# Causal attention block followed by a top-2 routed mixture of experts

A Trainium2 kernel in Tile, and a series of changes to it. Each change is traced through the code, then its result is given.

Eight batches are split into units of four heads. In unit `u` the kernel computes the score maxima of `u` (`maxima_tiles`) beside the exponentials and weighted values of `u - 1` (`values_tiles`), over twelve steps `k` with two pairs of heads each. Other work (layer norms, projections, output projection, routing) is written as generators that `pump` advances between pairs, spending a credit for PE, DVE and ACT; `finish_all` drains them at the end of each batch but the last, and once more after the loop. Under `manual_schedule` PE, Activation, DVE and Pool keep the order in which the code issues instructions, while Tile adds the waits and hands out slots of the tagged pools. Routing scatters tokens by expert into DRAM; afterwards the experts run over 256-token tiles, and the two chosen results per token are gathered, weighted, normalized and added.

## The inputs

The reference program's inputs, by name, type and shape:

~~~text
L0_attn_x: float32 [8, 1024, 256]
L0_attn_Wq: float32 [256, 256]
L0_attn_Wk: float32 [256, 256]
L0_attn_Wv: float32 [256, 256]
L0_attn_Wo: float32 [256, 256]
L0_ffn_router_weight: float32 [8, 256]
L0_ffn_router_bias: float32 [8]
L0_ffn_gate_up_proj: float32 [8, 256, 1024]
L0_ffn_gate_up_bias: float32 [8, 1024]
L0_ffn_down_proj: float32 [8, 512, 256]
L0_ffn_down_bias: float32 [8, 256]
~~~

## The kernel

This version passes the check below.

~~~python
import itertools
from collections import deque
from contextlib import ExitStack
import concourse.bass as bass
import concourse.tile as tile
from concourse import mybir
from concourse.bass import ds, ts
from concourse.masks import make_identity
from concourse._compat import with_exitstack
F32 = mybir.dt.float32
AF = mybir.ActivationFunctionType
ALU = mybir.AluOpType
AX = mybir.AxisListType
PSUM = bass.MemoryType.PSUM
P = 128
EPS = 1e-5
NEG = -3.0e38
ALPHA = 1.702
LIMIT = 7.0
def lockstep(*gens):
    live = list(gens)
    while live:
        for g in list(live):
            if next(g, "end") == "end":
                live.remove(g)
@with_exitstack
def attn_moe_kernel(
    ctx: ExitStack,
    tc: tile.TileContext,
    x: bass.AP,
    wq: bass.AP,
    wk: bass.AP,
    wv: bass.AP,
    wo: bass.AP,
    router_w: bass.AP,
    router_b: bass.AP,
    gate_up: bass.AP,
    gate_up_b: bass.AP,
    down: bass.AP,
    down_b: bass.AP,
    out: bass.AP,
):
    nc = tc.nc
    B, S, D = x.shape
    H = 16
    DH = D // H
    HS = 32
    HG = P // HS
    NG = H // HG
    VS = DH + 1
    KT = D // P
    NB = S // P
    QC = 512
    NC = S // QC
    E = router_w.shape[0]
    FF = down.shape[1]
    FT = FF // P
    TB = 512
    NT = B * S // TB
    NTB = TB // P
    I32 = mybir.dt.int32
    TOPK = 2
    TS = 256
    TN = TS // P
    R = B * S + TS
    ROWS = E * R + TS
    NTILES = (B * S * TOPK - E) // TS + E
    const = ctx.enter_context(tc.tile_pool(name="const", bufs=1))
    small = ctx.enter_context(tc.tile_pool(name="small", bufs=4))
    dram = ctx.enter_context(tc.tile_pool(name="dram", bufs=1, space=bass.MemoryType.DRAM))
    x1_dram = [
        dram.tile([P, NTB, D], F32, tag=f"x1d{t}", name=f"x1d{t}") for t in range(NT)
    ]
    xs_dram = dram.tile([ROWS, D], F32, name="xsd")
    ys_dram = dram.tile([NTILES * TS, D], F32, name="ysd")
    bias_dram = dram.tile([E, P, 2 * FT + D], F32, name="biasd")
    x_t = x.rearrange("b (t n p) d -> (b t) p n d", p=P, n=NTB)
    out_t = out.rearrange("b (t n p) d -> (b t) p n d", p=P, n=NTB)
    ident = const.tile([P, P], F32, name="ident")
    make_identity(nc, ident)
    nhalf = const.tile([P, NTB], F32, name="nhalf")
    nc.gpsimd.memset(nhalf, -0.5)
    cmask = const.tile([P, QC], F32, name="cmask")
    nc.gpsimd.memset(cmask, 0.0)
    nc.gpsimd.affine_select(
        out=cmask[:, QC - P :], in_=cmask[:, QC - P :], compare_op=ALU.is_ge, fill=NEG,
        base=0, pattern=[[-1, P]], channel_multiplier=1,
    )
    lower = const.tile([P, NTB, E, E], F32, name="lower")
    nc.gpsimd.memset(lower, 1.0)
    nc.gpsimd.affine_select(
        out=lower, in_=lower, compare_op=ALU.is_gt, fill=0.0,
        base=0, pattern=[[0, NTB], [1, E], [-1, E]], channel_multiplier=0,
    )
    upper = const.tile([P, NTB, E, E], F32, name="upper")
    nc.gpsimd.memset(upper, 1.0)
    nc.gpsimd.affine_select(
        out=upper, in_=upper, compare_op=ALU.is_gt, fill=0.0,
        base=0, pattern=[[0, NTB], [-1, E], [1, E]], channel_multiplier=0,
    )
    before = const.tile([P, P], F32, name="before")
    nc.gpsimd.memset(before, 1.0)
    nc.gpsimd.affine_select(
        out=before, in_=before, compare_op=ALU.is_gt, fill=0.0,
        base=0, pattern=[[1, P]], channel_multiplier=-1,
    )
    ones = const.tile([P, P], F32, name="ones")
    nc.gpsimd.memset(ones, 1.0)
    region = const.tile([P, NTB, E], F32, name="region")
    nc.gpsimd.iota(
        region, pattern=[[0, NTB], [R, E]], base=0, channel_multiplier=0,
        allow_small_or_imprecise_dtypes=True,
    )
    zeros = const.tile([P, TN, D], F32, name="zeros")
    nc.gpsimd.memset(zeros, 0.0)
    wT = {
        name: const.tile([P, KT, D], F32, name=f"w{name}T") for name in ("q", "k", "v", "o")
    }
    rwT = const.tile([P, KT, E], F32, name="rwT")
    rbias = const.tile([P, NTB, E], F32, name="rbias")
    slots = const.tile([P, NT, TOPK, NTB], I32, name="slots")
    is_r = const.tile([P, NT, TOPK, NTB, E], F32, name="is_r")
    chosen_w = const.tile([P, NT, TOPK, NTB], F32, name="chosen_w")
    count = const.tile([P, E], F32, name="count")
    nc.gpsimd.memset(count, 0.0)
    attn = ExitStack()
    xp = attn.enter_context(tc.tile_pool(name="xload", bufs=3))
    def load_x(b):
        xt = xp.tile([P, NB, D], F32, tag="x", name=f"x_{b}")
        for t in range(NB // NTB):
            nc.sync.dma_start(out=xt[:, ts(t, NTB), :], in_=x_t[b * (NB // NTB) + t])
        return xt
    xs = {0: load_x(0)}
    with tc.tile_pool(name="wprep", bufs=2) as wp, tc.tile_pool(
        name="wprep_ps", bufs=2, space=PSUM
    ) as wps:
        for name, w in (("q", wq), ("k", wk), ("v", wv), ("o", wo)):
            wr = wp.tile([P, KT, D], F32, tag="wr")
            nc.sync.dma_start(out=wr, in_=w.rearrange("(t p) i -> p t i", p=P))
            for kt in range(KT):
                ps = wps.tile([P, KT, P], F32, tag="wps")
                for ot in range(KT):
                    nc.tensor.transpose(ps[:, ot, :], wr[:, ot, ts(kt, P)], ident)
                psf = ps.rearrange("p t o -> p (t o)")
                if name == "q":
                    nc.scalar.activation(wT[name][:, kt, :], psf, AF.Copy, scale=DH**-0.5)
                else:
                    nc.vector.tensor_copy(wT[name][:, kt, :], psf)
        rwr = wp.tile([E, D], F32, tag="rwr")
        nc.sync.dma_start(out=rwr, in_=router_w)
        ps = wps.tile([P, KT, E], F32, tag="wps")
        for kt in range(KT):
            nc.tensor.transpose(ps[:, kt, :], rwr[:, ts(kt, P)], ident[:E, :E])
        nc.vector.tensor_copy(rwT, ps)
        gubr = wp.tile([E * 2 * FT, P], F32, tag="gubr")
        nc.sync.dma_start(out=gubr, in_=gate_up_b.rearrange("e (c p) -> (e c) p", p=P))
        ps = wps.tile([P, E * 2 * FT], F32, tag="wps")
        nc.tensor.transpose(ps, gubr, ident[: E * 2 * FT, : E * 2 * FT])
        bias = wp.tile([P, E, 2 * FT + D], F32, tag="bias")
        nc.vector.tensor_copy(bias[:, :, : 2 * FT], ps.rearrange("p (e c) -> p e c", e=E))
        nc.vector.tensor_scalar(
            bias[:, :, FT : 2 * FT], bias[:, :, FT : 2 * FT], 1.0, None, ALU.add
        )
        for e in range(E):
            nc.sync.dma_start(
                out=bias[:, e, 2 * FT :], in_=down_b[e].partition_broadcast(P)
            )
        nc.sync.dma_start(out=bias_dram.rearrange("e p c -> p e c"), in_=bias)
        for n in range(NTB):
            nc.sync.dma_start(out=rbias[:, n, :], in_=router_b.partition_broadcast(P))
    def ln_steps(src, nb):
        st = small.tile([P, NTB, 6], F32, tag="st", name="st")
        mv = small.tile([P, NTB, 2], F32, tag="mv", name="mv")
        for n in range(nb):
            nc.vector.bn_stats(st[:, n, :], src[:, n, :])
            nc.vector.bn_aggr(mv[:, n, :], st[:, n, :])
            yield 0, 0.6, 0
        ve = small.tile([P, NTB], F32, tag="ve", name="ve")
        nc.vector.tensor_scalar(
            ve[:, :nb], mv[:, :nb, 1:2].rearrange("p n c -> p (n c)"), EPS, None, ALU.add
        )
        rstd = small.tile([P, NTB], F32, tag="rstd", name="rstd")
        nc.gpsimd.tensor_tensor(rstd[:, :nb], ve[:, :nb], nhalf[:, :nb], ALU.pow)
        yield 0, 0.3, 0
        return mv, rstd
    def ln_stats(src, nb):
        steps = ln_steps(src, nb)
        while True:
            try:
                next(steps)
            except StopIteration as end:
                return end.value
    def ln_apply(dst, src, mv, rstd, n):
        nc.vector.tensor_scalar(
            dst, src, mv[:, n, 0:1], rstd[:, n : n + 1], ALU.subtract, ALU.mult
        )
    with attn:
        ap1 = attn.enter_context(tc.tile_pool(name="attn1", bufs=1))
        ap2 = attn.enter_context(tc.tile_pool(name="attn2", bufs=2))
        ptp = attn.enter_context(tc.tile_pool(name="pt", bufs=3))
        ps_a = attn.enter_context(tc.tile_pool(name="ps_a", bufs=3, space=PSUM))
        ps_b = attn.enter_context(tc.tile_pool(name="ps_b", bufs=4, space=PSUM))
        ps_v = attn.enter_context(tc.tile_pool(name="ps_v", bufs=1, space=PSUM))
        NU = 3
        vps, qPs, kPs = [], [], []
        uns, xnTs = {}, {}
        for i in range(2):
            vp = ap1.tile([P, NB, H * VS + HS - VS], F32, name=f"vpad{i}")
            nc.gpsimd.memset(vp, 1.0)
            vps.append(vp)
        for i in range(NU):
            qPs.append(ap1.tile([P, S], F32, name=f"qP{i}"))
            kp = ap1.tile([P, S], F32, name=f"kP{i}")
            nc.gpsimd.memset(kp, 1.0)
            kPs.append(kp)
        def prep(b):
            xt = xs[b]
            xnT = ap1.tile([P, KT, S], F32, tag="xnT", name=f"xnT_{b}")
            xnTs[b] = xnT
            for t in range(NB // NTB):
                mv, rstd = yield from ln_steps(xt[:, ts(t, NTB), :], NTB)
                xn = ap2.tile([P, NTB, D], F32, tag="xn", name=f"xn_{b}_{t}")
                for n in range(NTB):
                    ln_apply(xn[:, n, :], xt[:, t * NTB + n, :], mv, rstd, n)
                    yield 0, 0.45, 0
                for kt in range(KT):
                    ps = ps_b.tile([P, NTB, P], F32, tag="b", name=f"xps_{b}_{t}_{kt}")
                    for n in range(NTB):
                        nc.tensor.transpose(ps[:, n, :], xn[:, n, ts(kt, P)], ident)
                    nc.scalar.copy(xnT[:, kt, ts(t, TB)], ps.rearrange("p n c -> p (n c)"))
                    yield 0.5, 0, 0.6
            for n2 in range(NB // 2):
                ps = ps_b.tile([P, 2, D], F32, tag="b", name=f"vps_{b}_{n2}")
                for k in range(2):
                    for kt in range(KT):
                        nc.tensor.matmul(
                            ps[:, k, :], lhsT=xnT[:, kt, ts(2 * n2 + k, P)], rhs=wT["v"][:, kt, :],
                            start=(kt == 0), stop=(kt == KT - 1),
                        )
                nc.scalar.copy(
                    vps[b % 2][:, ts(n2, 2), : H * VS].rearrange(
                        "p n (h c) -> p n h c", c=VS
                    )[:, :, :, :DH],
                    ps.rearrange("p n (h d) -> p n h d", d=DH),
                )
                yield 1.75, 0, 0.6
        def project(b):
            for g2 in range(NG // 2):
                for name in ("q", "k"):
                    un = ap1.tile([P, S], F32, tag=f"un{name}{g2}", name=f"un{name}_{b}_{g2}")
                    uns[b, g2, name] = un
                    for c in range(NC):
                        ps = ps_b.tile([P, QC], F32, tag="b", name=f"pj{name}_{b}_{g2}_{c}")
                        for kt in range(KT):
                            nc.tensor.matmul(
                                ps, lhsT=wT[name][:, kt, ts(g2, P)], rhs=xnTs[b][:, kt, ts(c, QC)],
                                start=(kt == 0), stop=(kt == KT - 1),
                            )
                        nc.scalar.copy(un[:, ts(c, QC)], ps)
                        yield 1.75, 0, 0.6
        def spread(u):
            b, g = divmod(u, NG)
            for name, dsts in (("q", qPs), ("k", kPs)):
                for hh in range(HG):
                    nc.sync.dma_start(
                        out=dsts[u % NU][ds(hh * HS, DH), :],
                        in_=uns[b, g // 2, name][ds((g % 2 * HG + hh) * DH, DH), :],
                    )
        A_TILES, B_TILES = [], []
        for c in reversed(range(NC)):
            i0, n = c * QC // P, QC // P
            A_TILES += [(i0 + i, cc, QC) for cc in range(c) for i in range(n)]
            A_TILES += [(i0 + i, c, (i + 1) * P) for i in reversed(range(n))]
            B_TILES += [(c, j, max(0, (j - i0) * P)) for j in range(i0 + n)]
        def maxima_tiles(u):
            b, g = divmod(u, NG)
            qP, kP = qPs[u % NU], kPs[u % NU]
            mx = ap2.tile([P, HG, NB, NC], F32, tag="mx", name=f"mx_{u}")
            nc.gpsimd.memset(mx, NEG)
            def rows(c):
                n = QC // P
                nm = ap2.tile([P, HG, n], F32, tag="nm", name=f"nm_{u}_{c}")
                nc.vector.tensor_reduce(nm, mx[:, :, ts(c, n), :], AX.X, ALU.max, negate=True)
                yield 0, 0.2, 0
                ps = ps_b.tile([HG * n, P], F32, tag="b", name=f"nmps_{u}_{c}")
                nc.tensor.transpose(ps, nm.rearrange("p h i -> p (h i)"), ident)
                nmT = ap2.tile([HG * n, P], F32, tag="nmT", name=f"nmT_{u}_{c}")
                nc.vector.tensor_copy(nmT, ps)
                for hh in range(HG):
                    nc.sync.dma_start(
                        out=qP[hh * HS + DH : hh * HS + DH + 1, ts(c, QC)].rearrange(
                            "o (i q) -> o i q", q=P
                        ),
                        in_=nmT[ts(hh, n), :],
                    )
                yield 0.1, 0.3, 0
            left = {c: sum(i * P // QC == c for i, _, _ in A_TILES) for c in range(NC)}
            def head(k, hh):
                i, c, w = A_TILES[k]
                r = ds(hh * HS, DH)
                ps = ps_a.tile([P, QC], F32, tag="a", name=f"sa_{u}_{k}_{hh}")
                def scores():
                    nc.tensor.matmul(
                        ps[:, :w], lhsT=qP[r, ts(i, P)], rhs=kP[r, ds(c * QC, w)],
                        start=True, stop=True,
                    )
                def reduce():
                    m = mx[:, hh, i, c : c + 1]
                    if c == i * P // QC:
                        nc.vector.tensor_tensor_reduce(
                            out=ps[:, :w], in0=ps[:, :w], in1=cmask[:, QC - w :],
                            scale=1.0, scalar=NEG, op0=ALU.add, op1=ALU.max, accum_out=m,
                        )
                    else:
                        nc.vector.tensor_reduce(m, ps[:, :w], AX.X, ALU.max)
                return scores, reduce
            def done(k):
                c = A_TILES[k][0] * P // QC
                left[c] -= 1
                if not left[c]:
                    urgent.append(rows(c))
            return head, done
        def values_tiles(u):
            b, g = divmod(u, NG)
            qP, kP, vp = qPs[u % NU], kPs[u % NU], vps[b % 2]
            state = {}
            def head(k, hh):
                c, j, off = B_TILES[k]
                if k not in state:
                    state[k] = ptp.tile([P, HG, QC], F32, tag="pT", name=f"pT_{u}_{k}")
                pT = state[k]
                r = ds(hh * HS, VS)
                ps = ps_b.tile([P, QC], F32, tag="b", name=f"sb_{u}_{k}_{hh}")
                def scores():
                    nc.tensor.matmul(
                        ps[:, off:], lhsT=kP[r, ts(j, P)], rhs=qP[r, ds(c * QC + off, QC - off)],
                        start=True, stop=True,
                    )
                def exps():
                    nc.scalar.activation(pT[:, hh, off:], ps[:, off:], AF.Exp)
                return scores, exps
            def masked(k):
                c, j, off = B_TILES[k]
                if j * P >= c * QC:
                    d = state[k][:, :, off : off + P]
                    nc.gpsimd.affine_select(
                        out=d, in_=d, compare_op=ALU.is_ge, fill=0.0,
                        base=0, pattern=[[0, HG], [1, P]], channel_multiplier=-1,
                    )
            def weighted(k):
                c, j, off = B_TILES[k]
                last = j == (c + 1) * QC // P - 1
                if j == 0:
                    state["av"] = ps_v.tile([P, QC], F32, tag="v", name=f"av_{u}_{c}")
                av, pT = state["av"], state.pop(k)
                for hh in range(HG):
                    nc.tensor.matmul(
                        av[ds(hh * HS, HS), off:],
                        lhsT=vp[:, j, ds((g * HG + hh) * VS, HS)],
                        rhs=pT[:, hh, off:],
                        start=(j == 0), stop=last,
                    )
                if last:
                    avs = ap2.tile([P, QC], F32, tag="avs", name=f"avs_{u}_{c}")
                    nc.scalar.copy(avs, av)
                    urgent.append(normalize(u, c, avs))
            return head, masked, weighted
        a_toks = {}
        def normalize(u, c, avs):
            b, g = divmod(u, NG)
            n = QC // P
            if (b, c) not in a_toks:
                a_toks[b, c] = ap2.tile([P, n, H, DH], F32, tag=f"atok{c}", name=f"atok_{b}_{c}")
            a = a_toks[b, c]
            ps = ps_b.tile([P, n, P], F32, tag="b", name=f"avt_{u}_{c}")
            for i in range(n):
                nc.tensor.transpose(ps[:, i, :], avs[:, ts(i, P)], ident)
            ph = ps.rearrange("p i (h r) -> p i h r", r=HS)
            rec = ap2.tile([P, n, HG], F32, tag="rec", name=f"rec_{u}_{c}")
            nc.vector.reciprocal(rec, ph[:, :, :, DH : DH + 1].rearrange("p i h o -> p i (h o)"))
            nc.vector.tensor_tensor(
                a[:, :, ts(g, HG), :], ph[:, :, :, :DH],
                rec.unsqueeze(3).to_broadcast([P, n, HG, DH]), ALU.mult,
            )
            if g == NG - 1:
                back.append(finish(b, c))
            yield 0.5, 0.65, 0
        def finish(b, c):
            a = a_toks.pop((b, c)).rearrange("p n h d -> p n (h d)")
            aT = ap2.tile([P, KT, QC], F32, tag="aT", name=f"aT_{b}_{c}")
            for kt in range(KT):
                ps = ps_b.tile([P, NTB, P], F32, tag="b", name=f"aps_{b}_{c}_{kt}")
                for n in range(NTB):
                    nc.tensor.transpose(ps[:, n, :], a[:, n, ts(kt, P)], ident)
                nc.scalar.copy(aT[:, kt, :], ps.rearrange("p n q -> p (n q)"))
                yield 0.5, 0, 0.6
            y = ap2.tile([P, NTB, D], F32, tag="y", name=f"y_{b}_{c}")
            for n2 in range(NTB // 2):
                ps = ps_b.tile([P, 2, D], F32, tag="b", name=f"yps_{b}_{c}_{n2}")
                for k in range(2):
                    for kt in range(KT):
                        nc.tensor.matmul(
                            ps[:, k, :], lhsT=aT[:, kt, ts(n2 * 2 + k, P)], rhs=wT["o"][:, kt, :],
                            start=(kt == 0), stop=(kt == KT - 1),
                        )
                nc.scalar.copy(y[:, ts(n2, 2), :], ps)
                yield 1.75, 0, 0.6
            mv, rstd = yield from ln_steps(y, NTB)
            for n in range(NTB):
                ln_apply(y[:, n, :], y[:, n, :], mv, rstd, n)
                nc.gpsimd.tensor_tensor(y[:, n, :], y[:, n, :], xs[b][:, c * NTB + n, :], ALU.add)
                yield 0, 0.45, 0
            nc.sync.dma_start(out=x1_dram[b * NC + c], in_=y)
            yield from route(b * NC + c, y)
        def route(t, x1):
            mv, rstd = yield from ln_steps(x1, NTB)
            xn = ap2.tile([P, NTB, D], F32, tag="xn2", name=f"xn2_{t}")
            for n in range(NTB):
                ln_apply(xn[:, n, :], x1[:, n, :], mv, rstd, n)
                yield 0, 0.45, 0
            xT = ap1.tile([P, KT, TB], F32, tag="xT", name=f"xT_{t}")
            for kt in range(KT):
                ps = ps_b.tile([P, NTB, P], F32, tag="b", name=f"x2ps_{t}_{kt}")
                for n in range(NTB):
                    nc.tensor.transpose(ps[:, n, :], xn[:, n, ts(kt, P)], ident)
                nc.scalar.copy(xT[:, kt, :], ps.rearrange("p n c -> p (n c)"))
                yield 0.5, 0, 0.6
            lps = ps_b.tile([P, NTB, E], F32, tag="b", name=f"lps_{t}")
            for n in range(NTB):
                for kt in range(KT):
                    nc.tensor.matmul(
                        lps[:, n, :], lhsT=xT[:, kt, ts(n, P)], rhs=rwT[:, kt, :],
                        start=(kt == 0), stop=(kt == KT - 1),
                    )
            lg = ap2.tile([P, NTB, E], F32, tag="lg", name=f"lg_{t}")
            nc.vector.tensor_tensor(lg, lps, rbias, ALU.add)
            yield 0.9, 0.2, 0
            mx = small.tile([P, NTB], F32, tag="lmx", name="lmx")
            nc.vector.tensor_reduce(mx, lg, AX.X, ALU.max)
            nc.vector.tensor_tensor(
                lg, lg, mx.unsqueeze(2).to_broadcast([P, NTB, E]), ALU.subtract
            )
            sc = ap2.tile([P, NTB, E], F32, tag="sc", name=f"sc_{t}")
            nc.scalar.activation(
                sc.rearrange("p n e -> p (n e)"), lg.rearrange("p n e -> p (n e)"), AF.Exp
            )
            yield 0, 0.4, 0.2
            sm = small.tile([P, NTB], F32, tag="lsm", name="lsm")
            nc.vector.tensor_reduce(sm, sc, AX.X, ALU.add)
            nc.vector.reciprocal(sm, sm)
            nc.vector.tensor_tensor(
                sc, sc, sm.unsqueeze(2).to_broadcast([P, NTB, E]), ALU.mult
            )
            yield 0, 0.5, 0
            rank = ap2.tile([P, NTB, E], F32, tag="rank", name=f"rank_{t}")
            s_j = sc.unsqueeze(2).to_broadcast([P, NTB, E, E])
            s_e = sc.unsqueeze(3).to_broadcast([P, NTB, E, E])
            gt = ap1.tile([P, NTB, E, E], F32, tag="gt", name=f"gt_{t}")
            ge = ap1.tile([P, NTB, E, E], F32, tag="ge", name=f"ge_{t}")
            nc.vector.tensor_tensor(gt, s_j, s_e, ALU.is_gt)
            nc.vector.tensor_tensor(ge, s_j, s_e, ALU.is_ge)
            yield 0, 0.8, 0
            nc.vector.tensor_tensor(gt, gt, upper, ALU.mult)
            nc.vector.tensor_tensor(ge, ge, lower, ALU.mult)
            yield 0, 0.8, 0
            nc.vector.tensor_tensor(ge, ge, gt, ALU.add)
            nc.vector.tensor_reduce(rank, ge, AX.X, ALU.add)
            yield 0, 0.8, 0
            chosen = ap2.tile([P, NTB, E], F32, tag="chosen", name=f"chosen_{t}")
            for r in range(TOPK):
                nc.vector.tensor_scalar(is_r[:, t, r], rank, float(r), None, ALU.is_equal)
            nc.vector.tensor_scalar(chosen, rank, float(TOPK), None, ALU.is_lt)
            cps = ps_b.tile([P, 2, NTB, E], F32, tag="b", name=f"cps_{t}")
            for k, m in enumerate((before, ones)):
                nc.tensor.matmul(
                    cps[:, k].rearrange("p n e -> p (n e)"), lhsT=m,
                    rhs=chosen.rearrange("p n e -> p (n e)"), start=True, stop=True,
                )
            yield 0.2, 0.5, 0
            slot = ap2.tile([P, NTB, E], F32, tag="slot", name=f"slot_{t}")
            nc.vector.tensor_tensor(slot, cps[:, 0], region, ALU.add)
            for n in range(NTB):
                nc.vector.tensor_tensor(slot[:, n, :], slot[:, n, :], count, ALU.add)
                nc.vector.tensor_tensor(count, count, cps[:, 1, n, :], ALU.add)
                yield 0, 0.4, 0
            for of, dst in ((slot, slots), (sc, chosen_w)):
                pick = ap2.tile([P, TOPK, NTB, E], F32, tag="pick", name=f"pick_{t}")
                nc.vector.tensor_tensor(
                    pick, is_r[:, t], of.unsqueeze(1).to_broadcast([P, TOPK, NTB, E]), ALU.mult
                )
                if dst is slots:
                    sf = ap2.tile([P, TOPK, NTB], F32, tag="sf", name=f"sf_{t}")
                    nc.vector.tensor_reduce(sf, pick, AX.X, ALU.add)
                    nc.vector.tensor_copy(slots[:, t], sf)
                else:
                    nc.vector.tensor_reduce(chosen_w[:, t], pick, AX.X, ALU.add)
                yield 0, 0.6, 0
            for n in range(NTB):
                for r in range(TOPK):
                    nc.gpsimd.indirect_dma_start(
                        out=xs_dram[:, :],
                        out_offset=bass.IndirectOffsetOnAxis(ap=slots[:, t, r, n : n + 1], axis=0),
                        in_=xn[:, n, :], in_offset=None,
                    )
                    yield 0, 0.1, 0
        urgent, back = deque(), deque()
        credit = [0.0, 0.0, 0.0]
        def pump(*us):
            for i, more in enumerate(us):
                credit[i] = min(credit[i] + more, 1.0)
            while (urgent or back) and min(credit) >= 0:
                jobs = urgent or back
                cost = next(jobs[0], None)
                if cost is None:
                    jobs.popleft()
                else:
                    for i, c in enumerate(cost):
                        credit[i] -= c
        def finish_all():
            while urgent or back:
                jobs = urgent or back
                if next(jobs[0], None) is None:
                    jobs.popleft()
        K = len(A_TILES)
        DELAY = 2
        engines = mybir.EngineType
        with tc.manual_schedule(
            engines={engines.PE, engines.Activation, engines.DVE, engines.Pool}
        ):
            for _ in itertools.chain(prep(0), project(0)):
                pass
            spread(0)
            second, late = None, deque()
            for u in range(B * NG + 1):
                first = None
                if u < B * NG:
                    b, g = divmod(u, NG)
                    if b + 1 < B and g == 1:
                        xs[b + 1] = load_x(b + 1)
                        back.append(prep(b + 1))
                    if g < NG - 1:
                        spread(u + 1)
                    if b + 1 < B and g == 2:
                        back.append(project(b + 1))
                    first = maxima_tiles(u)
                for k in range(K):
                    for pair in range(2):
                        heads = []
                        for i in range(2):
                            if first:
                                heads.append(first[0](k, 2 * pair + i))
                            if second:
                                heads.append(second[0](k, 2 * (1 - pair) + i))
                        for scores, _ in reversed(heads):
                            scores()
                        for _, use in heads:
                            use()
                        if not pair and (len(late) > DELAY - 1 or (late and not second)):
                            f, kk = late.popleft()
                            f(kk)
                        if pair:
                            if first:
                                first[1](k)
                            if second:
                                second[1](k)
                                late.append((second[2], k))
                        pump(0.45, 0.4, 0.6)
                if u < B * NG and g == NG - 1 and b + 1 < B:
                    finish_all()
                    spread(u + 1)
                second = values_tiles(u) if first else None
            while late:
                f, kk = late.popleft()
                f(kk)
            finish_all()
    m1 = ctx.enter_context(tc.tile_pool(name="moe1", bufs=1))
    m2 = ctx.enter_context(tc.tile_pool(name="moe2", bufs=2))
    m3 = ctx.enter_context(tc.tile_pool(name="moe3", bufs=3))
    ps_gu = ctx.enter_context(tc.tile_pool(name="ps_gu", bufs=4, space=PSUM))
    ps_dn = ctx.enter_context(tc.tile_pool(name="ps_dn", bufs=2, space=PSUM))
    ps_x = ctx.enter_context(tc.tile_pool(name="ps_x", bufs=2, space=PSUM))
    cnt = m1.tile([P, E], I32, name="cnt")
    nc.vector.tensor_scalar(cnt, count, float(TS - 1), None, ALU.add)
    nc.vector.tensor_scalar(cnt, cnt, TS.bit_length() - 1, None, ALU.logical_shift_right)
    ntile = m1.tile([P, E], F32, name="ntile")
    nc.vector.tensor_copy(ntile, cnt)
    ends = m1.tile([P, E], F32, name="ends")
    nc.vector.tensor_copy(ends, ntile)
    for e in range(1, E):
        nc.vector.tensor_tensor(
            ends[:, e : e + 1], ends[:, e - 1 : e], ntile[:, e : e + 1], ALU.add
        )
    step = m1.tile([P, E], F32, name="step")
    nc.vector.tensor_scalar(step, ntile, float(-TS), float(R), ALU.mult, ALU.add)
    itile = m1.tile([P, NTILES, E], F32, name="itile")
    nc.gpsimd.iota(
        itile, pattern=[[1, NTILES], [0, E]], base=0, channel_multiplier=0,
        allow_small_or_imprecise_dtypes=True,
    )
    past = m1.tile([P, NTILES, E], F32, name="past")
    nc.vector.tensor_tensor(
        past, itile, ends.unsqueeze(1).to_broadcast([P, NTILES, E]), ALU.is_ge
    )
    tab = m1.tile([P, 2, NTILES], F32, name="tab")
    nc.vector.tensor_reduce(tab[:, 0], past, AX.X, ALU.add)
    nc.vector.tensor_scalar(tab[:, 0], tab[:, 0], float(E - 1), None, ALU.min)
    nc.vector.tensor_tensor(
        past, past, step.unsqueeze(1).to_broadcast([P, NTILES, E]), ALU.mult
    )
    nc.vector.tensor_reduce(tab[:, 1], past, AX.X, ALU.add)
    nc.vector.scalar_tensor_tensor(
        tab[:, 1], itile[:, :, 0], float(TS), tab[:, 1], ALU.mult, ALU.add
    )
    nc.vector.tensor_scalar(tab[:, 1], tab[:, 1], float(E * R), None, ALU.min)
    itab = m1.tile([P, 2, NTILES], I32, name="itab")
    nc.vector.tensor_copy(itab, tab)
    shift = m1.tile([P, E], F32, name="shift")
    nc.vector.tensor_tensor(shift, ends, ntile, ALU.subtract)
    nc.vector.tensor_scalar(shift, shift, float(TS), None, ALU.mult)
    nc.vector.tensor_tensor(shift, shift, region[:, 0, :], ALU.subtract)
    nr = NT * TOPK * NTB
    moved = m1.tile([P, nr, E], F32, name="moved")
    nc.vector.tensor_tensor(
        moved, is_r.rearrange("p t r n e -> p (t r n) e"),
        shift.unsqueeze(1).to_broadcast([P, nr, E]), ALU.mult,
    )
    places = m1.tile([P, nr], F32, name="places")
    nc.vector.tensor_reduce(places, moved, AX.X, ALU.add)
    nc.vector.tensor_tensor(
        places, places, slots.rearrange("p t r n -> p (t r n)"), ALU.add
    )
    yslots = m1.tile([P, NT, TOPK, NTB], I32, name="yslots")
    nc.vector.tensor_copy(yslots.rearrange("p t r n -> p (t r n)"), places)
    tail = m1.tile([P, E], F32, name="tail")
    nc.vector.tensor_tensor(tail, count, region[:, 0, :], ALU.add)
    itail = m1.tile([P, E], I32, name="itail")
    nc.vector.tensor_copy(itail, tail)
    def loaded(ap, most):
        return nc.values_load(
            ap, engines=[mybir.EngineType.SP], min_val=0, max_val=most,
            skip_runtime_bounds_check_because="tables made on the chip from counts of tokens",
        )
    def rows(dram_tile, at):
        return dram_tile[ds(at, TS), :].rearrange("(n p) d -> p n d", p=P)
    nc.sync.dma_start(out=rows(xs_dram, E * R), in_=zeros)
    for e in range(E):
        at = loaded(itail[0:1, e : e + 1], E * R)
        nc.sync.dma_start(out=rows(xs_dram, at), in_=zeros)
    def load_tile(i):
        e = loaded(itab[0:1, 0, i : i + 1], E - 1)
        at = loaded(itab[0:1, 1, i : i + 1], E * R)
        xs_sb = m3.tile([P, TN, D], F32, tag="xs", name=f"xs_{i}")
        nc.sync.dma_start(out=xs_sb, in_=rows(xs_dram, at))
        wg = m3.tile([P, KT, 2 * FF], F32, tag="wg", name=f"wg_{i}")
        nc.sync.dma_start(
            out=wg, in_=gate_up[ds(e, 1), :, :].rearrange("o (t p) f -> p (o t) f", p=P)
        )
        bs = m3.tile([P, 2 * FT + D], F32, tag="bs", name=f"bs_{i}")
        nc.sync.dma_start(
            out=bs, in_=bias_dram[ds(e, 1), :, :].rearrange("o p c -> p (o c)")
        )
        wd = m3.tile([P, FT, D], F32, tag="wd", name=f"wd_{i}")
        nc.sync.dma_start(
            out=wd, in_=down[ds(e, 1), :, :].rearrange("o (t p) d -> p (o t) d", p=P)
        )
        return xs_sb, wg, bs, wd
    def turned(i, xs_sb):
        ps = ps_x.tile([P, KT, TS], F32, tag="x", name=f"xtps_{i}")
        for kt in range(KT):
            for n in range(TN):
                nc.tensor.transpose(ps[:, kt, ts(n, P)], xs_sb[:, n, ts(kt, P)], ident)
        xT = m2.tile([P, KT, TS], F32, tag="xsT", name=f"xsT_{i}")
        nc.scalar.copy(xT, ps)
        return xT
    def hidden(i, xT, wg, bs, act):
        for f in range(FT):
            ps = ps_gu.tile([P, 2, TS], F32, tag="gu", name=f"gu_{i}_{f}")
            for half in range(2):
                for kt in range(KT):
                    nc.tensor.matmul(
                        ps[:, half, :],
                        lhsT=wg[:, kt, ds(half * FF + f * P, P)],
                        rhs=xT[:, kt, :],
                        start=(kt == 0), stop=(kt == KT - 1),
                    )
            gt = m3.tile([P, TS], F32, tag="gate", name=f"gate_{i}_{f}")
            nc.vector.tensor_scalar(
                gt, ps[:, 0, :], bs[:, f : f + 1], LIMIT, ALU.add, ALU.min
            )
            sg = m3.tile([P, TS], F32, tag="sig", name=f"sig_{i}_{f}")
            nc.scalar.activation(sg, gt, AF.Sigmoid, scale=ALPHA)
            up = m3.tile([P, TS], F32, tag="up", name=f"up_{i}_{f}")
            nc.vector.tensor_scalar(
                up, ps[:, 1, :], bs[:, FT + f : FT + f + 1], LIMIT + 1.0, ALU.add, ALU.min
            )
            nc.gpsimd.tensor_tensor(sg, sg, gt, ALU.mult)
            nc.vector.scalar_tensor_tensor(
                act[:, f, :], up, 1.0 - LIMIT, sg, ALU.max, ALU.mult
            )
            yield
    def lower_half(i, act, wd, bs):
        ps = ps_dn.tile([P, TN, D], F32, tag="dn", name=f"dn_{i}")
        for n in range(TN):
            for f in range(FT):
                nc.tensor.matmul(
                    ps[:, n, :], lhsT=act[:, f, ts(n, P)], rhs=wd[:, f, :],
                    start=(f == 0), stop=(f == FT - 1),
                )
            yield
        y = m2.tile([P, TN, D], F32, tag="ys", name=f"ys_{i}")
        nc.vector.tensor_tensor(
            y, ps, bs[:, 2 * FT :].unsqueeze(1).to_broadcast([P, TN, D]), ALU.add
        )
        nc.sync.dma_start(out=rows(ys_dram, i * TS), in_=y)
        yield
    AHEAD = 2
    loads = {i: load_tile(i) for i in range(AHEAD)}
    xTs = {0: turned(0, loads[0][0])}
    behind = None
    for i in range(NTILES):
        if i + AHEAD < NTILES:
            loads[i + AHEAD] = load_tile(i + AHEAD)
        _, wg, bs, wd = loads.pop(i)
        act = m2.tile([P, FT, TS], F32, tag="act", name=f"act_{i}")
        streams = [hidden(i, xTs.pop(i), wg, bs, act)]
        if behind is not None:
            streams.append(behind)
        lockstep(*streams)
        if i + 1 < NTILES:
            xTs[i + 1] = turned(i + 1, loads[i + 1][0])
        behind = lower_half(i, act, wd, bs)
    lockstep(behind)
    def load_both(t):
        x1 = m3.tile([P, NTB, D], F32, tag="x1", name=f"x1_{t}")
        nc.sync.dma_start(out=x1, in_=x1_dram[t])
        yy = m3.tile([P, TOPK, NTB, D], F32, tag="yy", name=f"yy_{t}")
        for n in range(NTB):
            for r in range(TOPK):
                nc.gpsimd.indirect_dma_start(
                    out=yy[:, r, n, :], out_offset=None, in_=ys_dram[:, :],
                    in_offset=bass.IndirectOffsetOnAxis(ap=yslots[:, t, r, n : n + 1], axis=0),
                )
        return x1, yy
    both = {t: load_both(t) for t in range(2)}
    for t in range(NT):
        if t + 2 < NT:
            both[t + 2] = load_both(t + 2)
        x1, yy = both.pop(t)
        acc = m2.tile([P, NTB, D], F32, tag="acc", name=f"acc_{t}")
        for n in range(NTB):
            nc.scalar.activation(
                acc[:, n, :], yy[:, 0, n, :], AF.Copy, scale=chosen_w[:, t, 0, n : n + 1]
            )
            nc.vector.scalar_tensor_tensor(
                acc[:, n, :], yy[:, 1, n, :], chosen_w[:, t, 1, n : n + 1], acc[:, n, :],
                ALU.mult, ALU.add,
            )
        mv, rstd = ln_stats(acc, NTB)
        for n in range(NTB):
            ln_apply(acc[:, n, :], acc[:, n, :], mv, rstd, n)
        o = m2.tile([P, NTB, D], F32, tag="o", name=f"o_{t}")
        nc.gpsimd.tensor_tensor(o, acc, x1, ALU.add)
        nc.sync.dma_start(out=out_t[t], in_=o)
_INS = [
    "L0_attn_x", "L0_attn_Wq", "L0_attn_Wk", "L0_attn_Wv", "L0_attn_Wo",
    "L0_ffn_router_weight", "L0_ffn_router_bias", "L0_ffn_gate_up_proj",
    "L0_ffn_gate_up_bias", "L0_ffn_down_proj", "L0_ffn_down_bias",
]
_OUTS = [((8, 1024, 256), "float32")]
def kernel(**inputs):
    import numpy as _np
    import concourse.bacc as _bacc
    import concourse.tile as _tile
    from concourse import mybir as _mybir
    from concourse.bass_utils import run_bass_kernel_spmd as _run
    nc = _bacc.Bacc("TRN2", target_bir_lowering=False, num_devices=1)
    arrays, args = {}, []
    for name in _INS:
        a = _np.ascontiguousarray(inputs[name])
        arrays[f"in_{name}_dram"] = a
        args.append(
            nc.dram_tensor(
                f"in_{name}_dram", a.shape, _mybir.dt.from_np(a.dtype), kind="ExternalInput"
            ).ap()
        )
    for i, (shape, dtype) in enumerate(_OUTS):
        dt = _mybir.dt.from_np(_np.dtype(dtype))
        args.append(nc.dram_tensor(f"out_{i}_dram", shape, dt, kind="ExternalOutput").ap())
    with _tile.TileContext(nc) as tc:
        attn_moe_kernel(tc, *args)
    r = _run(nc, [arrays], core_ids=[0])
    got = tuple(r.results[0][f"out_{i}_dram"] for i in range(len(_OUTS)))
    return got[0]
~~~

## The check

Each version is built for the chip and then run in the instruction-level simulator with its race detector on. The run must end, and the outputs must be finite and agree with the reference within bounds. A version can fail by a data race (a PSUM bank conflict among them), a semaphore race, a deadlock, NaN or inf, wrong values, a read of memory that it has not written, or a refusal by the build. The simulator fills memory that was never written with NaN and refuses most reads of bytes that still belong to an earlier tile. Tile gives a tile its slot at its first write; tiles of one tag take their slots in the order in which the code first writes them, while other ready work may be reordered; a deadlock over slots is found when the kernel is built.

## Change 1, to the kernel above

~~~diff
--- before.py
+++ after.py
@@ -318,7 +318,7 @@
                 c = A_TILES[k][0] * P // QC
                 left[c] -= 1
                 if not left[c]:
-                    urgent.append(rows(c))
+                    back.appendleft(rows(c))
             return head, done
         def values_tiles(u):
             b, g = divmod(u, NG)
@@ -363,7 +363,7 @@
                 if last:
                     avs = ap2.tile([P, QC], F32, tag="avs", name=f"avs_{u}_{c}")
                     nc.scalar.copy(avs, av)
-                    urgent.append(normalize(u, c, avs))
+                    back.appendleft(normalize(u, c, avs))
             return head, masked, weighted
         a_toks = {}
         def normalize(u, c, avs):
~~~

The change puts the `rows` and `normalize` jobs at the front of `back` instead of at the end of `urgent`. Two things are to be checked: whether every `rows(c)` issues its writes of the maxima rows of `qP` before `values_tiles` issues score matmuls that read them, and whether a job overtaken partway in `back` holds no tile slot that the overtaking job must have to finish.

`done(7)` queues `rows(1)` just before the pump of `k = 7`, pair 1. `values_tiles(u)` first reads that half of `qP` at `k = 0` of unit `u + 1`, nine pumps on. A step costs at most 1.75, 0.8 and 0.6, so four calls of `pump(0.45, 0.4, 0.6)` make every credit non-negative. Only `normalize(u - 1, 1)`, one step queued at `k = 9`, can pass `rows(1)`, whose two steps are out by `k = 10`. `rows(0)`, queued at `k = 11`, is read at `k = 8` of the next unit, 17 pumps on, and again only one `normalize` passes it.

The overtaking jobs take `nm`, `nmT`, `rec`, `atok` and one `ps_b` tile. Among the jobs in `back`, only `route` keeps a `ps_b` tile over a yield, `cps`. Three of four slots remain, and their readers are issued in the same pair or step. A paused `rows` holds `nm`, which `normalize` does not use. The only push made inside a step, `back.append(finish(b, c))`, goes to the far end, so `popleft` removes the ended job.

Verdict: it passes the check.

Result: the version passed the check.

## Change 2, on top of change 1

~~~diff
--- before.py
+++ after.py
@@ -124,7 +124,7 @@
     count = const.tile([P, E], F32, name="count")
     nc.gpsimd.memset(count, 0.0)
     attn = ExitStack()
-    xp = attn.enter_context(tc.tile_pool(name="xload", bufs=3))
+    xp = attn.enter_context(tc.tile_pool(name="xload", bufs=2))
     def load_x(b):
         xt = xp.tile([P, NB, D], F32, tag="x", name=f"x_{b}")
         for t in range(NB // NTB):
@@ -383,7 +383,7 @@
                 rec.unsqueeze(3).to_broadcast([P, n, HG, DH]), ALU.mult,
             )
             if g == NG - 1:
-                back.append(finish(b, c))
+                back.appendleft(finish(b, c))
             yield 0.5, 0.65, 0
         def finish(b, c):
             a = a_toks.pop((b, c)).rearrange("p n h d -> p n (h d)")
@@ -411,7 +411,8 @@
                 nc.gpsimd.tensor_tensor(y[:, n, :], y[:, n, :], xs[b][:, c * NTB + n, :], ALU.add)
                 yield 0, 0.45, 0
             nc.sync.dma_start(out=x1_dram[b * NC + c], in_=y)
-            yield from route(b * NC + c, y)
+            back.appendleft(route(b * NC + c, y))
+            yield 0, 0, 0
         def route(t, x1):
             mv, rstd = yield from ln_steps(x1, NTB)
             xn = ap2.tile([P, NTB, D], F32, tag="xn2", name=f"xn2_{t}")
@@ -503,24 +504,23 @@
                         in_=xn[:, n, :], in_offset=None,
                     )
                     yield 0, 0.1, 0
-        urgent, back = deque(), deque()
+        back = deque()
         credit = [0.0, 0.0, 0.0]
         def pump(*us):
             for i, more in enumerate(us):
                 credit[i] = min(credit[i] + more, 1.0)
-            while (urgent or back) and min(credit) >= 0:
-                jobs = urgent or back
-                cost = next(jobs[0], None)
+            while back and min(credit) >= 0:
+                job = back[0]
+                cost = next(job, None)
                 if cost is None:
-                    jobs.popleft()
+                    back.remove(job)
                 else:
                     for i, c in enumerate(cost):
                         credit[i] -= c
         def finish_all():
-            while urgent or back:
-                jobs = urgent or back
-                if next(jobs[0], None) is None:
-                    jobs.popleft()
+            while back:
+                if next(back[0], None) is None:
+                    back.popleft()
         K = len(A_TILES)
         DELAY = 2
         engines = mybir.EngineType
@@ -536,6 +536,7 @@
                 if u < B * NG:
                     b, g = divmod(u, NG)
                     if b + 1 < B and g == 1:
+                        finish_all()
                         xs[b + 1] = load_x(b + 1)
                         back.append(prep(b + 1))
                     if g < NG - 1:
@@ -551,7 +552,7 @@
                                 heads.append(first[0](k, 2 * pair + i))
                             if second:
                                 heads.append(second[0](k, 2 * (1 - pair) + i))
-                        for scores, _ in reversed(heads):
+                        for scores, _ in heads:
                             scores()
                         for _, use in heads:
                             use()
~~~

The change cuts `xload` to two buffers, keeps one front-loaded `back` queue with `route` as its own job, calls `finish_all` before `load_x`, and issues scores in forward order. Two things are to be checked: whether each `ps_a` and `ps_b` slot is freed without waiting on later scores, and whether `finish`'s last read of `xs[b - 1]` precedes any `prep(b + 1)` instruction that waits for the load into that slot.

A pair writes two of three `ps_a` slots and two of four `ps_b` slots, and each is freed by its own `reduce` or `exps`, issued in that pair. Forward order adds no wait on a later score.

`weighted(11)` of unit 3 leaves `late` at unit 5, `k = 1`. Only then are `normalize(3, 0)` and `finish(0, 0)`, a reader of `xs[0]`, queued. The new `finish_all()` has emptied `back`, so `prep(2)` heads it. PE credit of 1.0 at unit 4, `k = 9` loses 1.5, gains 0.9 and loses 1.75 at `k = 10`; four pumps, the last at unit 5, `k = 0`, pair 0, lift it to 0.45. That pump issues `bn_stats` on the new `x`.

Its load needs an `xload` slot; both hold batches 0 and 1, and batch 0 waits for `finish(0, 0)`. VectorE is strict FIFO (the Trainium skill, "PSUM — Partial Sum Buffer"), so the reduces of heads 2 and 3 stand behind `bn_stats`. With head 0 of `k = 1` they fill `ps_a`; head 1's matmul stops PE ahead of `normalize(3, 0)`. The circle is closed.

Verdict: it deadlocks.

Result: the version deadlocked.

~~~text
DeadlockException: Deadlock detected!
Tile x_2_2439 (needed by I-2440, InstDMACopy from kernel.py::131) is waiting for a slot of tag 'x' of pool 'xload' (bufs=2); all of that tag's slots are held by x_0_123, x_1_538.
Tile sa_5_1_1_2493 (needed by I-2497, InstMatmult from kernel.py::303) is waiting for a slot of tag 'a' of pool 'ps_a' (bufs=3); all of that tag's slots are held by sa_5_0_2_2476, sa_5_0_3_2478, sa_5_1_0_2490.
If the tiles on a line above must be live at the same time, raise bufs= for their tag or give some of them another tag.
  line 790, in kernel: with _tile.TileContext(nc) as tc:
~~~

## Change 3, to the kernel above

~~~diff
--- before.py
+++ after.py
@@ -536,6 +536,7 @@
                 if u < B * NG:
                     b, g = divmod(u, NG)
                     if b + 1 < B and g == 1:
+                        finish_all()
                         xs[b + 1] = load_x(b + 1)
                         back.append(prep(b + 1))
                     if g < NG - 1:
@@ -551,7 +552,7 @@
                                 heads.append(first[0](k, 2 * pair + i))
                             if second:
                                 heads.append(second[0](k, 2 * (1 - pair) + i))
-                        for scores, _ in reversed(heads):
+                        for scores, _ in heads:
                             scores()
                         for _, use in heads:
                             use()
~~~

The change calls `finish_all` before each `load_x` inside the unit loop and issues the score matmuls in the order of `heads` instead of reversed. Two things are to be checked: whether `prep(b + 1)` overwrites its `vps` buffer only after every `weighted` call still in `late` has read it, and whether the new matmul order lets each `ps_a` and `ps_b` slot be freed before its next tile.

`prep(b + 1)` starts in unit `4b + 1` and writes `vps[(b + 1) % 2]`, which batch `b - 1` read. At that moment `late` holds `weighted` for `k = 10` and `k = 11` of unit `4b - 1`, popped at `k = 0` and `k = 1`, pair 0. Two pumps come before the second pop. They can issue at most 1.0 + 0.4 of DVE credit plus one overshooting step of 0.6. Ahead of its first `vps` copy `prep` yields 2 × (2.4 + 0.3 + 1.8) = 9.0 of DVE cost. Both reads are therefore issued first. The load itself takes the third `xload` slot, from batch `b - 2`, whose `finish` jobs were drained at the end of unit `4b - 1`.

In a pair all scores precede all uses: two `sa` tiles against three `ps_a` slots, two `sb` tiles against four `ps_b` slots, of which `cps` keeps at most one. The slots of an earlier pair return through `reduce` and `exps` already issued, and all that those wait for was issued before them. Forward order leaves these counts unchanged.

Verdict: it passes the check.

Result: the version passed the check.

## Change 4, on top of change 1

~~~diff
--- before.py
+++ after.py
@@ -124,7 +124,7 @@
     count = const.tile([P, E], F32, name="count")
     nc.gpsimd.memset(count, 0.0)
     attn = ExitStack()
-    xp = attn.enter_context(tc.tile_pool(name="xload", bufs=3))
+    xp = attn.enter_context(tc.tile_pool(name="xload", bufs=2))
     def load_x(b):
         xt = xp.tile([P, NB, D], F32, tag="x", name=f"x_{b}")
         for t in range(NB // NTB):
@@ -383,7 +383,7 @@
                 rec.unsqueeze(3).to_broadcast([P, n, HG, DH]), ALU.mult,
             )
             if g == NG - 1:
-                back.append(finish(b, c))
+                back.appendleft(finish(b, c))
             yield 0.5, 0.65, 0
         def finish(b, c):
             a = a_toks.pop((b, c)).rearrange("p n h d -> p n (h d)")
@@ -411,7 +411,8 @@
                 nc.gpsimd.tensor_tensor(y[:, n, :], y[:, n, :], xs[b][:, c * NTB + n, :], ALU.add)
                 yield 0, 0.45, 0
             nc.sync.dma_start(out=x1_dram[b * NC + c], in_=y)
-            yield from route(b * NC + c, y)
+            back.appendleft(route(b * NC + c, y))
+            yield 0, 0, 0
         def route(t, x1):
             mv, rstd = yield from ln_steps(x1, NTB)
             xn = ap2.tile([P, NTB, D], F32, tag="xn2", name=f"xn2_{t}")
@@ -503,24 +504,23 @@
                         in_=xn[:, n, :], in_offset=None,
                     )
                     yield 0, 0.1, 0
-        urgent, back = deque(), deque()
+        back = deque()
         credit = [0.0, 0.0, 0.0]
         def pump(*us):
             for i, more in enumerate(us):
                 credit[i] = min(credit[i] + more, 1.0)
-            while (urgent or back) and min(credit) >= 0:
-                jobs = urgent or back
-                cost = next(jobs[0], None)
+            while back and min(credit) >= 0:
+                job = back[0]
+                cost = next(job, None)
                 if cost is None:
-                    jobs.popleft()
+                    back.remove(job)
                 else:
                     for i, c in enumerate(cost):
                         credit[i] -= c
         def finish_all():
-            while urgent or back:
-                jobs = urgent or back
-                if next(jobs[0], None) is None:
-                    jobs.popleft()
+            while back:
+                if next(back[0], None) is None:
+                    back.popleft()
         K = len(A_TILES)
         DELAY = 2
         engines = mybir.EngineType
@@ -536,6 +536,7 @@
                 if u < B * NG:
                     b, g = divmod(u, NG)
                     if b + 1 < B and g == 1:
+                        finish_all()
                         xs[b + 1] = load_x(b + 1)
                         back.append(prep(b + 1))
                     if g < NG - 1:
~~~

The change cuts `xload` to two buffers, merges the queues into a front-loaded `back` with `route` as its own job, and calls `finish_all` before `load_x`. Two things are to be checked: whether all reads of `xs[b - 1]`, including those from work still in `late`, are issued ahead of `prep(b + 1)` instructions waiting for that slot, and whether `finish_all` and `pump` remove only the job that ended.

`weighted(11)` of unit 3 sits in `late` until unit 5, `k = 1`, pair 0; it alone leads to `normalize(3, 0)` and then `finish(0, 0)`, which reads `xs[0]`. `finish_all()` drains `back` but not `late`, so after `load_x(2)` the queue holds only `prep(2)`. PE credit falls to -1.35 at unit 4, `k = 10`; four pumps lift it to 0.45 at unit 5, `k = 0`, pair 0, where `prep(2)` issues `bn_stats` on the new `x`.

The load waits for one of two `xload` slots, held by batches 0 and 1. Batch 0's slot waits for `finish(0, 0)`. DVE cannot pass `bn_stats`, so heads 2 and 3 of `k = 0` keep two `ps_a` slots. In reversed order head 1 of `k = 1` takes the third, and head 0's matmul waits on PE, ahead of the transposes of `normalize(3, 0)`. So `finish(0, 0)` never runs.

Removal is sound: `normalize` and `finish` yield after their push, so an ended job is still `back[0]`, and `back.remove(job)` names it. The circle over `xload` stands.

Verdict: it deadlocks.

Result: the version deadlocked.

~~~text
DeadlockException: Deadlock detected!
Tile x_2_2439 (needed by I-2440, InstDMACopy from kernel.py::131) is waiting for a slot of tag 'x' of pool 'xload' (bufs=2); all of that tag's slots are held by x_0_123, x_1_538.
Tile sa_5_1_0_2490 (needed by I-2498, InstMatmult from kernel.py::303) is waiting for a slot of tag 'a' of pool 'ps_a' (bufs=3); all of that tag's slots are held by sa_5_0_2_2476, sa_5_0_3_2478, sa_5_1_1_2493.
If the tiles on a line above must be live at the same time, raise bufs= for their tag or give some of them another tag.
  line 790, in kernel: with _tile.TileContext(nc) as tc:
~~~

## Change 5, on top of change 1

~~~diff
--- before.py
+++ after.py
@@ -124,7 +124,7 @@
     count = const.tile([P, E], F32, name="count")
     nc.gpsimd.memset(count, 0.0)
     attn = ExitStack()
-    xp = attn.enter_context(tc.tile_pool(name="xload", bufs=3))
+    xp = attn.enter_context(tc.tile_pool(name="xload", bufs=2))
     def load_x(b):
         xt = xp.tile([P, NB, D], F32, tag="x", name=f"x_{b}")
         for t in range(NB // NTB):
@@ -383,7 +383,7 @@
                 rec.unsqueeze(3).to_broadcast([P, n, HG, DH]), ALU.mult,
             )
             if g == NG - 1:
-                back.append(finish(b, c))
+                back.appendleft(finish(b, c))
             yield 0.5, 0.65, 0
         def finish(b, c):
             a = a_toks.pop((b, c)).rearrange("p n h d -> p n (h d)")
@@ -411,7 +411,8 @@
                 nc.gpsimd.tensor_tensor(y[:, n, :], y[:, n, :], xs[b][:, c * NTB + n, :], ALU.add)
                 yield 0, 0.45, 0
             nc.sync.dma_start(out=x1_dram[b * NC + c], in_=y)
-            yield from route(b * NC + c, y)
+            back.appendleft(route(b * NC + c, y))
+            yield 0, 0, 0
         def route(t, x1):
             mv, rstd = yield from ln_steps(x1, NTB)
             xn = ap2.tile([P, NTB, D], F32, tag="xn2", name=f"xn2_{t}")
@@ -503,24 +504,23 @@
                         in_=xn[:, n, :], in_offset=None,
                     )
                     yield 0, 0.1, 0
-        urgent, back = deque(), deque()
+        back = deque()
         credit = [0.0, 0.0, 0.0]
         def pump(*us):
             for i, more in enumerate(us):
                 credit[i] = min(credit[i] + more, 1.0)
-            while (urgent or back) and min(credit) >= 0:
-                jobs = urgent or back
-                cost = next(jobs[0], None)
+            while back and min(credit) >= 0:
+                job = back[0]
+                cost = next(job, None)
                 if cost is None:
-                    jobs.popleft()
+                    back.remove(job)
                 else:
                     for i, c in enumerate(cost):
                         credit[i] -= c
         def finish_all():
-            while urgent or back:
-                jobs = urgent or back
-                if next(jobs[0], None) is None:
-                    jobs.popleft()
+            while back:
+                if next(back[0], None) is None:
+                    back.popleft()
         K = len(A_TILES)
         DELAY = 2
         engines = mybir.EngineType
~~~

The change cuts `xload` to two buffers and keeps one queue, `back`, in which `finish` and a separate `route` job go to the front. Two things are to be checked: whether a `route` or `finish` job overtaken by another holds no single-buffer tile such as `xT`, `gt` or `ge`, and whether both `finish` jobs reading `xs[b - 1]` are issued before `prep(b + 1)` waits for its slot.

`finish(b - 1, 1)` has issued only its PE steps, with no `xT`, `gt` or `ge`, when `normalize(4b - 1, 0)`, queued at `k = 1` of unit `4b + 1`, puts `finish(b - 1, 0)` ahead of it at `k = 2`. `prep(b + 1)` lies behind both, so their reads of `xs[b - 1]` are issued first. What the overtaken job does hold is one of two `y` slots.

In batch 7 no `finish_all()` runs before the loop ends. `finish(6, 1)` starts in unit 28 and is overtaken in unit 29. PE credit binds until unit 29, `k = 7`; from there through unit 32, `k = 8`, DVE credit totals at most 1.0 + 74 × 0.4 = 30.6. Before `route` issues its last `ln_apply` on the `y` of (6, 1) stand 16.6 for (6, 0), 4.5 for `finish(6, 1)`, 4.05 in `route`, 3.0 for six `rows` and 3.9 for six `normalize`: 32.05.

At `k = 9` `finish(7, 1)` jumps ahead and then takes the other slot. After the loop `finish(7, 0)` goes first: its copy waits for a `y` slot, its `bn_stats` waits for that copy, and the `ln_apply` that would free one stands behind on DVE.

Verdict: it deadlocks.

Result: the version deadlocked.

~~~text
DeadlockException: Deadlock detected!
Tile y_7_0_16473 (needed by I-16479, InstTensorCopy from kernel.py::406) is waiting for a slot of tag 'y' of pool 'attn2' (bufs=2); all of that tag's slots are held by y_6_1_14708, y_7_1_16410.
If the tiles on a line above must be live at the same time, raise bufs= for their tag or give some of them another tag.
  line 789, in kernel: with _tile.TileContext(nc) as tc:
~~~

## Change 6, on top of change 1

~~~diff
--- before.py
+++ after.py
@@ -383,7 +383,7 @@
                 rec.unsqueeze(3).to_broadcast([P, n, HG, DH]), ALU.mult,
             )
             if g == NG - 1:
-                back.append(finish(b, c))
+                back.appendleft(finish(b, c))
             yield 0.5, 0.65, 0
         def finish(b, c):
             a = a_toks.pop((b, c)).rearrange("p n h d -> p n (h d)")
@@ -411,7 +411,8 @@
                 nc.gpsimd.tensor_tensor(y[:, n, :], y[:, n, :], xs[b][:, c * NTB + n, :], ALU.add)
                 yield 0, 0.45, 0
             nc.sync.dma_start(out=x1_dram[b * NC + c], in_=y)
-            yield from route(b * NC + c, y)
+            back.appendleft(route(b * NC + c, y))
+            yield 0, 0, 0
         def route(t, x1):
             mv, rstd = yield from ln_steps(x1, NTB)
             xn = ap2.tile([P, NTB, D], F32, tag="xn2", name=f"xn2_{t}")
@@ -503,24 +504,23 @@
                         in_=xn[:, n, :], in_offset=None,
                     )
                     yield 0, 0.1, 0
-        urgent, back = deque(), deque()
+        back = deque()
         credit = [0.0, 0.0, 0.0]
         def pump(*us):
             for i, more in enumerate(us):
                 credit[i] = min(credit[i] + more, 1.0)
-            while (urgent or back) and min(credit) >= 0:
-                jobs = urgent or back
-                cost = next(jobs[0], None)
+            while back and min(credit) >= 0:
+                job = back[0]
+                cost = next(job, None)
                 if cost is None:
-                    jobs.popleft()
+                    back.remove(job)
                 else:
                     for i, c in enumerate(cost):
                         credit[i] -= c
         def finish_all():
-            while urgent or back:
-                jobs = urgent or back
-                if next(jobs[0], None) is None:
-                    jobs.popleft()
+            while back:
+                if next(back[0], None) is None:
+                    back.popleft()
         K = len(A_TILES)
         DELAY = 2
         engines = mybir.EngineType
@@ -536,6 +536,7 @@
                 if u < B * NG:
                     b, g = divmod(u, NG)
                     if b + 1 < B and g == 1:
+                        finish_all()
                         xs[b + 1] = load_x(b + 1)
                         back.append(prep(b + 1))
                     if g < NG - 1:
@@ -551,7 +552,7 @@
                                 heads.append(first[0](k, 2 * pair + i))
                             if second:
                                 heads.append(second[0](k, 2 * (1 - pair) + i))
-                        for scores, _ in reversed(heads):
+                        for scores, _ in heads:
                             scores()
                         for _, use in heads:
                             use()
~~~

The change keeps one queue, `back`, puts `finish` and a separate `route` job at its front, calls `finish_all` before `load_x`, and issues scores in forward order. Two things are to be checked: whether a `prep(b + 1)` overtaken by `finish` and `route` leaves them every `small`, `ap1` and `ap2` slot they need, and whether each `ps_a` and `ps_b` slot is freed without waiting on later scores.

A `prep(b + 1)` overtaken at `k = 1` holds one `st` and `mv` of four and has not yet written `xnT`; `finish` and `route` use `aT`, `y`, `xn2`, `xT` and further `small` slots, so it blocks nothing. Scores take two of three `ps_a` and two of four `ps_b` slots a pair, freed by uses issued in that pair. Both places hold.

The third is `finish` overtaking `finish`, with two `y` slots. Both `finish_all()` calls in the loop require `b + 1 < B`, so batch 7 has none. `finish(6, 0)` passes `finish(6, 1)` in unit 29. PE credit binds until `k = 7` there; through unit 32, `k = 8`, 74 pumps give at most 1.0 + 29.6 = 30.6 of DVE credit. The last `ln_apply` on the `y` of (6, 1) comes after 16.6 + 4.5 + 4.05 of `finish` and `route` cost and 6.9 of `rows` and `normalize`, 32.05 in all.

`finish(7, 1)` then takes the front and the second slot, and after the loop `finish(7, 0)` precedes both. Its `nc.scalar.copy` needs a third `y`; on DVE its `bn_stats`, waiting for that copy, blocks the `ln_apply` that would release one.

Verdict: it deadlocks.

Result: the version deadlocked.

~~~text
DeadlockException: Deadlock detected!
Tile y_7_0_16473 (needed by I-16479, InstTensorCopy from kernel.py::406) is waiting for a slot of tag 'y' of pool 'attn2' (bufs=2); all of that tag's slots are held by y_6_1_14708, y_7_1_16410.
If the tiles on a line above must be live at the same time, raise bufs= for their tag or give some of them another tag.
  line 790, in kernel: with _tile.TileContext(nc) as tc:
~~~

## Change 7, to the kernel above

~~~diff
--- before.py
+++ after.py
@@ -190,8 +190,8 @@
                 next(steps)
             except StopIteration as end:
                 return end.value
-    def ln_apply(dst, src, mv, rstd, n):
-        nc.vector.tensor_scalar(
+    def ln_apply(dst, src, mv, rstd, n, engine=None):
+        (engine or nc.vector).tensor_scalar(
             dst, src, mv[:, n, 0:1], rstd[:, n : n + 1], ALU.subtract, ALU.mult
         )
     with attn:
@@ -221,8 +221,8 @@
                 mv, rstd = yield from ln_steps(xt[:, ts(t, NTB), :], NTB)
                 xn = ap2.tile([P, NTB, D], F32, tag="xn", name=f"xn_{b}_{t}")
                 for n in range(NTB):
-                    ln_apply(xn[:, n, :], xt[:, t * NTB + n, :], mv, rstd, n)
-                    yield 0, 0.45, 0
+                    ln_apply(xn[:, n, :], xt[:, t * NTB + n, :], mv, rstd, n, nc.gpsimd)
+                    yield 0, 0, 0
                 for kt in range(KT):
                     ps = ps_b.tile([P, NTB, P], F32, tag="b", name=f"xps_{b}_{t}_{kt}")
                     for n in range(NTB):
@@ -407,17 +407,17 @@
                 yield 1.75, 0, 0.6
             mv, rstd = yield from ln_steps(y, NTB)
             for n in range(NTB):
-                ln_apply(y[:, n, :], y[:, n, :], mv, rstd, n)
+                ln_apply(y[:, n, :], y[:, n, :], mv, rstd, n, nc.gpsimd)
                 nc.gpsimd.tensor_tensor(y[:, n, :], y[:, n, :], xs[b][:, c * NTB + n, :], ALU.add)
-                yield 0, 0.45, 0
+                yield 0, 0, 0
             nc.sync.dma_start(out=x1_dram[b * NC + c], in_=y)
             yield from route(b * NC + c, y)
         def route(t, x1):
             mv, rstd = yield from ln_steps(x1, NTB)
             xn = ap2.tile([P, NTB, D], F32, tag="xn2", name=f"xn2_{t}")
             for n in range(NTB):
-                ln_apply(xn[:, n, :], x1[:, n, :], mv, rstd, n)
-                yield 0, 0.45, 0
+                ln_apply(xn[:, n, :], x1[:, n, :], mv, rstd, n, nc.gpsimd)
+                yield 0, 0, 0
             xT = ap1.tile([P, KT, TB], F32, tag="xT", name=f"xT_{t}")
             for kt in range(KT):
                 ps = ps_b.tile([P, NTB, P], F32, tag="b", name=f"x2ps_{t}_{kt}")
@@ -507,7 +507,7 @@
         credit = [0.0, 0.0, 0.0]
         def pump(*us):
             for i, more in enumerate(us):
-                credit[i] = min(credit[i] + more, 1.0)
+                credit[i] = min(credit[i] + more, 4.0)
             while (urgent or back) and min(credit) >= 0:
                 jobs = urgent or back
                 cost = next(jobs[0], None)
@@ -564,7 +564,7 @@
                             if second:
                                 second[1](k)
                                 late.append((second[2], k))
-                        pump(0.45, 0.4, 0.6)
+                        pump(0.5, 0.45, 0.6)
                 if u < B * NG and g == NG - 1 and b + 1 < B:
                     finish_all()
                     spread(u + 1)
~~~

The change moves the attention phase's `ln_apply` calls to `nc.gpsimd` at zero cost, raises the credit cap to 4.0, and enlarges two `pump` amounts. Two things are to be checked: whether `prep(b + 1)`, running in longer bursts, writes `vps` only after the earlier batch's last `weighted` reads it, and whether the Pool instructions' fixed order never waits on work that itself waits for a later Pool instruction.

`prep(b + 1)` joins `back` in unit `4b + 1` behind `finish(b - 1, 1)` and its `route`, queued at `k = 9` of unit `4b`. Those two still yield 13.0 of DVE cost: 2.7 in `finish`, 10.3 in `route`. The last `weighted` of batch `b - 1` is issued at `k = 1`, pair 0, after eight pumps. Even from a full cap they grant 4.0 + 8 × 0.45 = 7.6, plus one overshooting step of 0.8. So `prep(b + 1)` has not started, and its `vps` writes come after that read.

The moved `ln_apply` reads and writes `xt`, `xn`, `y`, `mv` and `rstd`, all in SBUF, as Pool requires. It stands where it stood in the code: after the DVE `bn_aggr` and the Pool `pow` that feed it, before the transposes or the add that read it. `back` is first in, first out, so one `finish` with its `route` ends before another starts, and earlier `y`, `xn` and `xn2` tiles have their readers issued. `rows` and `normalize`, from `urgent`, use none of these tags. Every Pool wait points to earlier issued work.

Verdict: it passes the check.

Result: the version passed the check.
